# Causal multi-head attention plus quantised feed-forward product over four batches

A Trainium2 kernel in raw Bass, and a series of changes to it. Each change is traced through the code, then its result is given.

A prologue splits the QKV and output weights into fp16 high and low parts and quantises `w2` tile by tile, storing most of the results in DRAM. Each of the `B` batches then normalises and quantises `x`, forms the feed-forward part and stores it to `y_d`, builds `V`, and walks eight pairs of heads. For each pair, `pair_steps` gives the tensor, scalar, vector and gpsimd queues one common order of scores (`st`), value products (`pv`), projections and row maxima for the next pair, and output transposes. PSUM banks `WK`, `ST` and `PV` rotate. Counting semaphores such as `work_free`, `st_free`, `pv_full` and the DMA counters order all engines, and several of them begin with a starting increment from the vector queue.

## The inputs

The reference program's inputs, by name, type and shape:

~~~text
L0_attn_x: float32 [4, 1024, 1024]
L0_attn_W_qkv: float32 [3072, 1024]
L0_attn_b_qkv: float32 [3072]
L0_attn_W_out: float32 [1024, 1024]
L0_attn_b_out: float32 [1024]
L0_ffn_input2: float32 [1024, 1024]
L0_ffn_scale: float32 []
L0_ffn_scale1: float32 []
~~~

## The kernel

This version passes the check below. Parts that the changes do not touch are left out, as marked.

~~~python
import concourse.bass as bass
from concourse import mybir
from contextlib import ExitStack
B, S, H = 4, 1024, 1024
HEADS, D = 16, 64
PAIRS = HEADS // 2
T = 128
NT = S // T
CH = 512
VW = 2 * D + 2
ST_UNITS = [
    [(0, 0, 512)],
    [(1, 128, 384), (3, 384, 128)],
    [(2, 256, 256), (6, 768, 256)],
    [(0, 512, 512)], [(1, 512, 512)], [(2, 512, 512)], [(3, 512, 512)],
    [(4, 512, 512)],
    [(5, 640, 384), (7, 896, 128)],
]
MAX_UNITS = [
    [(0, 0, 128), (2, 0, 384)],
    [(1, 0, 256), (5, 512, 256)],
    [(3, 0, 512)],
    [(4, 0, 512)],
    [(4, 512, 128), (6, 512, 384)],
    [(5, 0, 512)],
# ... lines 26 to 29 left out
NU = len(ST_UNITS)
SEGS = 4
def block_at(kb, qt):
    for u, parts in enumerate(ST_UNITS):
        off = 0
        for k, q0, w in parts:
            if k == kb and q0 <= qt * T < q0 + w:
                return u, off + qt * T - q0
            off += w
    raise ValueError((kb, qt))
def pair_steps(with_next, first_pair=False):
    proj = [("proj", n, s) for n in range(4) for s in range(SEGS)] if with_next else []
    maxi = []
    if with_next:
        for h in range(2):
            maxi += [("max", h, u) for u in range(NU)] + [("mt", h, 0)]
    out = [("st", 0, 0), ("st", 0, 1)]
    att = [("st", 0, 2), ("st", 0, 3), ("st", 0, 4), ("pv", 0, 0), ("st", 0, 5), ("pv", 0, 1)]
    att += [("st", 0, 6), ("st", 0, 7), ("st", 0, 8), ("st", 1, 0), ("st", 1, 1), ("pv", 0, 2), ("pv", 0, 3)]
    att += [("st", 1, 2), ("st", 1, 3), ("st", 1, 4), ("pv", 1, 0), ("st", 1, 5), ("pv", 1, 1)]
    att += [("st", 1, 6), ("st", 1, 7), ("st", 1, 8)]
    tail = [("pv", 1, 2), ("pv", 1, 3)]
    while att or proj:
        if proj:
            out.append(proj.pop(0))
        if att:
            out.append(att.pop(0))
    k = 0
    for m in maxi:
        out.append(m)
        k += 1
        if tail and k in (2, 4, 6, 8):
            out.append(tail.pop(0))
    return out + tail + [("ot", 0, 0), ("ot", 1, 0), ("ot", 2, 0)]
OT_TILES = [(0, 3), (3, 3), (6, 2)]
W_PRO = 1 + 2 * 32
U_X, U_F, U_V = 3 * NT, 2 * NT, 2 * NT
U_NEXT = 4 + 2 * (NU + 1)
U_PAIR = U_NEXT + 3
AT_F = U_X
AT_V = AT_F + U_F
AT_P0 = AT_V + U_V
AT_PAIRS = AT_P0 + U_NEXT
AT_OUT = AT_PAIRS + (PAIRS - 1) * U_PAIR + 3
W_BATCH = AT_OUT + 2 * NT
assert U_PAIR % 3 == 0 and W_BATCH % 3 == 0
SHIFT = 32768.0
NEG = -1.0e30
def block_kernel(nc, x, w_qkv, b_qkv, w_out, b_out, w2, scale, scale1, out):
    fp32, f16, bf16 = mybir.dt.float32, mybir.dt.float16, mybir.dt.bfloat16
    u32 = mybir.dt.uint32
    ALU = mybir.AluOpType
    ACT = mybir.ActivationFunctionType
    AX = mybir.AxisListType
    wqk_d = nc.dram_tensor("wqk_split", (PAIRS, T, 4 * NT * T), f16, kind="Internal").ap()
    wv_d = nc.dram_tensor("wv_split", (NT, T, 2 * NT * T), f16, kind="Internal").ap()
    w2_d = nc.dram_tensor("w2_quantised", (NT, T, H), bf16, kind="Internal").ap()
    y_d = nc.dram_tensor("ffn_part", (B * NT, T, H), fp32, kind="Internal").ap()
# ... lines 88 to 90 left out
    with ctx:
        def sem(name):
            return ctx.enter_context(nc.semaphore(name))
        def small(name, shape, dt):
            return ctx.enter_context(nc.sbuf_tensor(name, shape, dt))
# ... lines 96 to 98 left out
        s_r = small("stack_region", [T, 8192], fp32)
        p_r = small("p_region", [T, NU * CH], fp32)
        o_r = small("ot_region", [T, 8192], fp32)
        wo_r = small("wo_region", [T, 8192], fp32)
# ... lines 103 to 109 left out
        pv_num = small("pv_num", [T, 2, 2, D], fp32)
        pv_rec = small("pv_rec", [T, 2, 2, 1], fp32)
        m_part = small("max_parts", [T, 2, NT, 2], fp32)
        m_neg = small("max_negated", [T, 2, NT], fp32)
# ... lines 114 to 116 left out
        V = v_r[:, :].bitcast(f16).rearrange("p (t h w) -> p t h w", t=NT, h=HEADS)
        wqk = w_r[:, :].bitcast(f16).rearrange("p (s q l k f) -> p s q l k f", s=2, q=2, l=2, k=NT)
        w2q = w_r[:, :].bitcast(bf16).rearrange("p (k n) -> p k n", k=NT)
        P = p_r[:, :].bitcast(f16).rearrange("p (u l q) -> p u l q", u=NU, l=2)
        xq = p_r[:, 0:4096].bitcast(bf16).rearrange("p (k t) -> p k t", k=NT)
        OT = o_r[:, :].bitcast(f16).rearrange("p (l g t) -> p l g t", l=2, g=PAIRS)
        WV = o_r[:, :].bitcast(f16).rearrange("p (g l k f) -> p g l k f", g=NT, l=2, k=NT)
        WO = wo_r[:, :].bitcast(f16).rearrange("p (l k n) -> p l k n", l=2, k=NT)
        stk = s_r[:, :].bitcast(f16).rearrange("p (r w t) -> p r w t", r=2, w=8)
        QA = [[stk[:, r, 2 * h, :] for h in range(2)] for r in range(2)]
        QB = [[stk[:, r, 2 * h + 1, :] for h in range(2)] for r in range(2)]
        KA = [[stk[:, r, 4 + h, :] for h in range(2)] for r in range(2)]
        KB = [[stk[:, r, 6 + h, :] for h in range(2)] for r in range(2)]
# ... lines 130 to 143 left out
        def s_(name, n=1):
            if name not in col:
                col[name] = (sum(w for _, w in col.values()), n)
            a, w = col[name]
            return sc[:, a:a + w]
        WK = [ctx.enter_context(nc.psum_tensor(f"work{i}", [T, CH], fp32)) for i in range(3)]
        ST = [ctx.enter_context(nc.psum_tensor(f"scores{i}", [T, CH], fp32)) for i in range(3)]
        PV = [ctx.enter_context(nc.psum_tensor(f"pv{i}", [T, CH], fp32)) for i in range(2)]
        work_full = sem("work_full")
        work_hi = sem("work_hi")
        work_free = sem("work_free")
        st_full = sem("st_full")
        st_exp = sem("st_exp")
        st_free = sem("st_free")
        pv_full = sem("pv_full")
        pv_half = sem("pv_half")
        pv_free = sem("pv_free")
        o_done = sem("o_done")
        m_ready = sem("m_ready")
        stage_dma = [sem(f"stage_dma{i}") for i in range(2)]
        m_dma = [sem(f"m_dma{i}") for i in range(2)]
# ... lines 165 to 167 left out
        y_dma = [sem(f"y_dma{i}") for i in range(2)]
        y_st = [sem(f"y_st{i}") for i in range(2)]
        out_st = [sem(f"out_st{i}") for i in range(2)]
        wv_dma, w2q_dma, bout_dma = sem("wv_dma"), sem("w2q_dma"), sem("bout_dma")
        raw_dma = [sem(f"raw_dma{i}") for i in range(4)]
        misc_dma = sem("misc_dma")
        w2_dma = sem("w2_dma")
        w2_st = sem("w2_st")
        wqk_st = [sem(f"wqk_st{i}") for i in range(2)]
        wv_st = [sem(f"wv_st{i}") for i in range(4)]
# ... lines 178 to 188 left out
        class Chain:
            def __init__(self, eng, s):
                self.eng, self.s, self.base, self.n = eng, s, 0, 0
            def step(self, ins):
                ins.then_inc(self.s, 1)
                self.n += 1
                self.eng.wait_ge(self.s, self.base + self.n)
        def until(eng, s, value):
            eng.wait_ge(s, value)
            eng.sem_inc(held, 1)
        block = ctx.enter_context(nc.Block())
        @block.sync
        def _(sp):
            sp.dma_start(ost[0:24, 0, :], b_qkv.rearrange("(a p) -> a p", p=T)).then_inc(misc_dma, 16)
            sp.dma_start(s_("scale"), scale.to_broadcast((T, 1))).then_inc(misc_dma, 16)
            sp.dma_start(s_("scale1"), scale1.to_broadcast((T, 1))).then_inc(misc_dma, 16)
            for g in range(4):
                src = w_qkv[g * 1024:(g + 1) * 1024, :] if g < 3 else w_out
                for i in range(NT):
                    sp.dma_start(raw[8 * g + i], src[i * T:(i + 1) * T, :]).then_inc(raw_dma[g], 16)
            with sp.Fori(0, NT) as t:
                until(sp, w2_st, 16 + t * 16)
                sp.dma_start(w2t[0], w2.rearrange("(k p) n -> k p n", p=T)[t, :, :]).then_inc(w2_dma, 16)
                until(sp, q_done, t + 1)
                sp.dma_start(w2_d[t, :, :], w2b[0]).then_inc(w2_st, 16)
            for p in range(PAIRS):
                sp.wait_ge(work_free, 3 + 17 + 6 * p + 4)
                sp.dma_start(wqk_d[p, :, :], w_r[:, 2048 * (p % 2):2048 * (p % 2) + 2048].bitcast(f16))\
                  .then_inc(wqk_st[p % 2], 16)
                sp.wait_ge(work_free, 3 + 17 + 6 * p + 6)
                sp.dma_start(wv_d[p, :, :], p_r[:, 1024 * (p % 4):1024 * (p % 4) + 1024].bitcast(f16))\
                  .then_inc(wv_st[p % 4], 16)
            sp.wait_ge(w2_st, 16 + 16 * NT)
            for q in wqk_st:
                sp.wait_ge(q, 16 * PAIRS // 2)
            for q in wv_st:
                sp.wait_ge(q, 16 * PAIRS // 4)
            def stacks(n, r, k):
                s, c = n % 2, slice((n % 2) * CH, (n % 2) * CH + CH)
                until(sp, work_free, k)
                for h in range(2):
                    hi, lo = stage[D * h:D * h + D, s, 0, :], stage[D * h:D * h + D, s, 1, :]
                    if n < 2:
                        todo = [(QA[r][h][0:D, c], hi), (QA[r][h][D:T, c], hi), (QB[r][h][0:D, c], lo)]
                    else:
                        todo = [(KA[r][h][0:D, c], hi), (KA[r][h][D:T, c], lo), (KB[r][h][0:D, c], hi)]
                    for dst, src in todo:
                        sp.dma_start(dst, src).then_inc(stage_dma[s], 16)
            def max_rows(h, r, k):
                until(sp, work_free, k)
                for part in range(2):
                    sp.dma_start(QB[r][h][D + part:D + part + 1, :], m_hl[:, h, part, :]).then_inc(m_dma[h], 16)
            with sp.Fori(0, B) as b:
                base = b * W_BATCH + W_PRO
                until(sp, work_full, base)
                sp.dma_start(o_r[:, :].bitcast(f16).rearrange("p (g n) -> p g n", g=NT),
                             wv_d.rearrange("g p n -> p g n")).then_inc(wv_dma, 16)
                sp.dma_start(w2q, w2_d.rearrange("k p n -> p k n")).then_inc(w2q_dma, 16)
                until(sp, out_st[0], 16 + b * 64)
                until(sp, out_st[1], 16 + b * 64)
                for t in range(NT):
                    if t >= 2:
                        until(sp, work_free, base + 3 + 3 * (t - 1))
                    sp.dma_start(xt[t % 2], x_t[b * NT + t, :, :]).then_inc(x_dma[t % 2], 16)
                until(sp, work_free, base + 3 + U_X)
                sp.dma_start(bout, b_out.rearrange("(a n) -> a n", a=1).to_broadcast((T, H)))\
                  .then_inc(bout_dma, 16)
                for t in range(NT):
                    if t >= 2:
                        until(sp, work_free, base + 3 + AT_F + 2 * (t - 1))
                    sp.dma_start(xt[t % 2], x_t[b * NT + t, :, :]).then_inc(xf_dma[t % 2], 16)
                    if t >= 1:
                        for half in range(2):
                            until(sp, work_free, base + 3 + AT_F + 2 * (t - 1) + half + 1)
                            sp.dma_start(y_d[b * NT + t - 1, :, half * CH:(half + 1) * CH], yst[half])\
                              .then_inc(y_st[half], 16)
                for half in range(2):
                    until(sp, work_free, base + 3 + AT_F + 2 * (NT - 1) + half + 1)
                    sp.dma_start(y_d[b * NT + NT - 1, :, half * CH:(half + 1) * CH], yst[half])\
                      .then_inc(y_st[half], 16)
                until(sp, work_full, base + AT_V)
                for s in range(2):
                    sp.dma_start(w_r[:, 2048 * s:2048 * s + 2048].bitcast(f16), wqk_d[s, :, :])\
                      .then_inc(w_dma[s], 16)
                for half in range(2):
                    until(sp, y_st[half], 16 + (b + 1) * NT * 16)
                for n in range(4):
                    stacks(n, 0, base + 3 + AT_P0 + n + 1)
                for h in range(2):
                    max_rows(h, 0, base + 3 + AT_P0 + 4 + (h + 1) * (NU + 1))
                def pair(p, r, with_next, load):
                    at = base + 3 + AT_PAIRS + p * U_PAIR
                    if load:
                        sp.dma_start(w_r[:, 2048 * r:2048 * r + 2048].bitcast(f16), wqk_d[p + 2, :, :])\
                          .then_inc(w_dma[r], 16)
                    if with_next:
                        until(sp, st_full, 1 + (b * PAIRS + p) * 2 * NU)
                        for n in range(4):
                            stacks(n, 1 - r, at + n + 1)
                        for h in range(2):
                            max_rows(h, 1 - r, at + 4 + (h + 1) * (NU + 1))
                with sp.Fori(0, PAIRS // 2 - 1) as j:
                    for r in range(2):
                        pair(2 * j + r, r, True, True)
                pair(PAIRS - 2, 0, True, False)
                until(sp, st_full, 1 + (b * PAIRS + PAIRS - 1) * 2 * NU)
                for t in range(NT):
                    if t >= 2:
                        until(sp, out_st[t % 2], 16 + b * 64 + 16 * (t // 2))
                    sp.dma_start(xt[t % 2], y_d[b * NT + t, :, :]).then_inc(y_dma[t % 2], 16)
                    if t >= 1:
                        until(sp, work_free, base + 3 + AT_OUT + 2 * t)
                        sp.dma_start(out_t[b * NT + t - 1, :, :], xt[(t - 1) % 2]).then_inc(out_st[(t - 1) % 2], 16)
                until(sp, work_free, base + 3 + AT_OUT + 2 * NT)
                sp.dma_start(out_t[b * NT + NT - 1, :, :], xt[1]).then_inc(out_st[1], 16)
            for s in range(2):
                until(sp, out_st[s], 16 + B * 64)
        @block.tensor
        def _(pe):
            def transposes(n, free, srcs, idt, out_of):
                pe.wait_ge(work_free, free)
                for i, s in enumerate(srcs):
                    ins = pe.transpose(out_of(i), s, idt)
                ins.then_inc(work_full, 1)
# ... lines 313 to 329 left out
            with pe.Fori(0, B) as b:
# ... lines 331 to 371 left out
                def proj(n, seg, s, k0, free):
                    bank = WK[(W_PRO + k0) % 3]
                    kind, c = n // 2, n % 2
                    if seg == 0:
                        pe.wait_ge(work_free, free + 1)
                    for k in range(seg * NT // SEGS, (seg + 1) * NT // SEGS):
                        for i, (lw, lx) in enumerate(((0, 0), (0, 1), (1, 0))):
                            ins = pe.matmul(bank[:, :], wqk[:, s, kind, lw, k, :],
                                            xs[:, lx, k, c * CH:(c + 1) * CH],
                                            start=(k == 0 and i == 0), stop=(k == NT - 1 and i == 2))
                    if seg == SEGS - 1:
                        ins.then_inc(work_full, 1)
# ... lines 384 to 397 left out
                def max_transpose(h, k0, free, ready):
                    bank = WK[(W_PRO + k0) % 3]
                    pe.wait_ge(work_free, free + 1)
                    pe.wait_ge(m_ready, ready)
                    pe.transpose(bank[0:NT, 0:T], m_neg[:, h, :], ident[:, :]).then_inc(work_full, 1)
# ... lines 403 to 415 left out
                def pair(p, r, with_next, turn):
# ... lines 417 to 420 left out
                    for kind, a, c in pair_steps(with_next):
                        if kind == "st":
                            if c == 0:
                                pe.wait_ge(m_dma[a], 32 + (gp + 1) * 32)
                            n = a * NU + c
                            bank = ST[n % 3]
                            pe.wait_ge(st_free, gp * 2 * NU + n + 1)
                            off = 0
                            for kb, q0, w in ST_UNITS[c]:
# ... lines 430 to 436 left out
                                off += w
                            ins.then_inc(st_full, 1)
                        elif kind == "pv":
                            n = a * 4 + c
                            head = 2 * p + a
                            bank = PV[n % 2]
                            pe.wait_ge(st_free, 3 + (gp * 2 + a) * NU + (3 if c < 2 else NU))
                            pe.wait_ge(pv_free, gp * 8 + n + 1)
                            for i in range(2):
                                qt = 2 * c + i
                                o = i * (2 * D + 1)
                                for kb in range(qt + 1):
# ... lines 449 to 452 left out
                                    ins = pe.matmul(bank[:, o:o + D + 1], P[:, u, 1, q:q + T],
                                                    V[:, kb, head, 0:D + 1], start=False, stop=(kb == qt),
                                                    skip_group_check=True)
                            ins.then_inc(pv_full, 1)
                        elif kind == "proj":
                            if a == 0 and c == 0:
# ... lines 459 to 462 left out
                        elif kind == "max":
                            if not waited:
                                for s in range(2):
                                    pe.wait_ge(stage_dma[s], 96 + (gp + 2) * 192)
                                waited = True
                            maxima(a, c, 1 - r, AT_PAIRS + k0, at + k0)
                            k0 += 1
                        elif kind == "mt":
                            max_transpose(a, AT_PAIRS + k0, at + k0, (gp + 1) * 2 + a + 1)
                            k0 += 1
                        elif kind == "ot":
                            if a == 0:
                                pe.wait_ge(o_done, 2 + (gp + 1) * 8)
                            t0, m = OT_TILES[a]
                            bank = WK[(W_PRO + AT_PAIRS + k0) % 3]
# ... lines 478 to 501 left out
        def _(act):
            act.wait_ge(sc_ready, 1)
            order = [(3, i) for i in range(8)]
            for p in range(PAIRS):
                order += [(0, p), (1, p), (2, p)]
            for i, (m, p) in enumerate(order):
                for g in range(2):
                    n = 1 + 2 * i + g
                    act.wait_ge(work_full, n + 1)
                    src = WK[n % 3][:, :].rearrange("p (k f) -> p k f", k=4)
                    if m == 3:
                        if i == 0 and g == 0:
                            act.wait_ge(w2_st, 16 + 16 * NT)
                        dst = WO[:, 0, 4 * g:4 * g + 4, p * T:(p + 1) * T]
                    elif m == 2:
                        if p >= 4:
                            act.wait_ge(wv_st[p % 4], 16 * (p // 4))
                        dst = wv_stage[:, p % 4, 0, 4 * g:4 * g + 4, :]
                    else:
                        if p >= 2:
                            act.wait_ge(wqk_st[p % 2], 16 * (p // 2))
                        dst = wqk[:, p % 2, m, 0, 4 * g:4 * g + 4, :]
                    act.activation(dst, src, ACT.Copy, scale=s_("w_s", 4)[:, m:m + 1]).then_inc(work_hi, 1)
            with act.Fori(0, B) as b:
                base = b * W_BATCH + W_PRO
                for t in range(NT):
                    for g in range(2):
                        n = W_PRO + 3 * t + g
                        act.wait_ge(work_full, base + 3 * t + g + 1)
                        act.activation(xs[:, 0, 4 * g:4 * g + 4, t * T:(t + 1) * T],
                                       WK[n % 3][:, :].rearrange("p (k f) -> p k f", k=4), ACT.Copy)\
                           .then_inc(work_hi, 1)
                for t in range(NT):
                    for half in range(2):
                        k0 = AT_V + 2 * t + half
                        act.wait_ge(work_full, base + k0 + 1)
                        act.activation(V[:, t, 8 * half:8 * half + 8, 0:D],
                                       WK[(W_PRO + k0) % 3][:, :].rearrange("p (h d) -> p h d", d=D),
                                       ACT.Copy, scale=s_("c_v")).then_inc(work_hi, 1)
                def proj(n, full, k0, gp, pair_col):
                    bank, s, kind = WK[(W_PRO + k0) % 3], n % 2, n // 2
                    act.wait_ge(work_full, full)
                    until(act, stage_dma[s], 96 + gp * 192 + (n // 2) * 96)
                    c = s_("c_q") if kind == 0 else s_("c_k")
                    bs = bias[:, kind, pair_col]
                    act.activation(stage[:, s, 0, :], bank[:, :], ACT.Identity, bias=bs, scale=c)
                    act.activation(bank[:, :], bank[:, :], ACT.Identity, bias=bs, scale=c).then_inc(work_hi, 1)
                def max_rows(h, full, k0, gp):
                    act.wait_ge(work_full, full)
                    act.wait_ge(m_dma[h], 32 + gp * 32)
                    act.activation(m_hl[:, h, 0, :], WK[(W_PRO + k0) % 3][0:NT, 0:T], ACT.Copy,
                                   scale=1.0 / SHIFT).then_inc(work_hi, 1)
                at = base + AT_P0
                for n in range(4):
                    proj(n, at + n + 1, AT_P0 + n, b * PAIRS, slice(0, 1))
                for h in range(2):
                    k0 = 4 + h * (NU + 1) + NU
                    max_rows(h, at + k0 + 1, AT_P0 + k0, b * PAIRS)
                def pair(p, r, with_next):
                    at = base + AT_PAIRS + p * U_PAIR
                    gp = b * PAIRS + p
                    k0 = 0
                    for kind, a, c in pair_steps(with_next):
                        if kind == "st":
                            n = a * NU + c
                            bank = ST[n % 3]
                            act.wait_ge(st_full, 1 + gp * 2 * NU + n + 1)
                            if c == 0:
                                act.wait_ge(pv_full, 2 + (gp * 2 + a) * 4)
                            if c == 2:
                                act.wait_ge(pv_full, 4 + (gp * 2 + a) * 4)
                            act.activation(P[:, c, 0, :], bank[:, :], ACT.Exp, scale=s_("e_s"))
                            act.activation(bank[:, :], bank[:, :], ACT.Exp, scale=s_("e_s")).then_inc(st_exp, 1)
                        elif kind == "pv":
                            n = a * 4 + c
                            act.wait_ge(pv_full, 4 + gp * 8 + n + 1)
                            act.wait_ge(pv_free, gp * 8 + n + 1)
                            src = PV[n % 2][:, 0:2 * (2 * D + 1)].rearrange("p (i w) -> p i w", i=2)
                            act.activation(pv_lo[:, n % 2, :, :], src[:, :, D + 1:2 * D + 1], ACT.Copy)\
                               .then_inc(pv_half, 1)
                        elif kind == "proj":
                            if c == SEGS - 1:
                                nxt = p + 1
                                proj(a, at + k0 + 1, AT_PAIRS + k0, gp + 1, slice(nxt, nxt + 1)
                                     if isinstance(nxt, int) else bass.ds(nxt, 1))
                                k0 += 1
                        elif kind == "max":
                            k0 += 1
                        elif kind == "mt":
                            max_rows(a, at + k0 + 1, AT_PAIRS + k0, gp + 1)
                            k0 += 1
                        elif kind == "ot":
                            t0, m = OT_TILES[a]
                            until(act, work_full, at + k0 + 1)
                            cp = slice(p, p + 1) if isinstance(p, int) else bass.ds(p, 1)
                            act.activation(OT[:, 0, p, t0 * T:(t0 + m) * T],
                                           WK[(W_PRO + AT_PAIRS + k0) % 3][:, 0:m * T], ACT.Identity,
                                           bias=bias[:, 2, cp]).then_inc(work_hi, 1)
                            k0 += 1
                with act.Fori(0, PAIRS // 2 - 1) as j:
                    for r in range(2):
                        pair(2 * j + r, r, True)
                pair(PAIRS - 2, 0, True)
                pair(PAIRS - 1, 1, False)
        HI_PRO = 64
        HI_X, HI_V, HI_NEXT = 2 * NT, 2 * NT, 6
        HI_PAIR = HI_NEXT + 3
        HI_BATCH = HI_X + HI_V + HI_NEXT + (PAIRS - 1) * HI_PAIR + 3
        @block.vector
        def _(v):
            me = Chain(v, dve)
            def quantise_dve(k, src, scale_ap, y, m, q):
                me.step(v.tensor_scalar(y, src, scale_ap, None, ALU.mult))
                me.step(v.tensor_scalar(m.bitcast(u32), y.bitcast(u32), 0x7F800000, None, ALU.bitwise_and))
                v.tensor_scalar(m, m, 2.0 ** -6, 1.5 * 2.0 ** 20, ALU.max, ALU.mult).then_inc(q_m, 1)
                v.wait_ge(q_q, k)
                v.tensor_scalar(y, q, 2.0 ** 119 * 1.125, 0.0, ALU.mult, ALU.mult).then_inc(q_z, 1)
            v.memset(m_part[:, :, :, :], NEG)
            v.sem_inc(work_free, 3)
            v.sem_inc(st_free, 3)
            v.sem_inc(st_full, 1)
            v.sem_inc(w2_st, 16)
            for i in range(2):
                v.sem_inc(out_st[i], 16)
                v.sem_inc(y_st[i], 16)
            v.sem_inc(pv_full, 4)
            v.sem_inc(pv_free, 2)
            v.sem_inc(stage_dma[0], 96)
            v.sem_inc(stage_dma[1], 96)
            v.sem_inc(m_dma[0], 32)
            v.sem_inc(m_dma[1], 32)
            rmx = s_("rmx", 8)
            mx = s_("mx", 7)
# ... lines 635 to 655 left out
            me.step(v.tensor_scalar(ew.bitcast(u32), g[:, 0:4].bitcast(u32), 0x7F800000, None, ALU.bitwise_and))
            def power(dst, src, e):
                return v.tensor_scalar(dst.bitcast(u32), src.bitcast(u32), -1.0, float((254 + e) << 23),
                                       ALU.mult, ALU.add)
            ss = s_("ss", 3)
# ... lines 661 to 672 left out
            v.wait_ge(misc_dma, 48)
            me.step(v.reciprocal(e1, s_("scale")))
            me.step(v.reciprocal(e2, s_("scale1")))
            me.step(v.tensor_tensor(s_("c_f"), e1, e2, ALU.mult))
            me.n_pro = me.n
# ... lines 678 to 685 left out
            for i, (m, p) in enumerate(order):
                for g2 in range(2):
# ... lines 688 to 695 left out
                    v.wait_ge(work_hi, n)
                    v.scalar_tensor_tensor(out=lo, in0=src, scalar=s_("w_s", 4)[:, m:m + 1], in1=hi,
                                           op0=ALU.mult, op1=ALU.subtract).then_inc(work_free, 1)
            stats = s_("stats", 12)
# ... lines 700 to 704 left out
            PER_X = 5
            with v.Fori(0, B) as b:
# ... lines 707 to 709 left out
                for t in range(NT):
# ... lines 711 to 713 left out
                    me.step(v.bn_stats(stats[:, 6:12], a[:, CH:H]))
                    v.sem_inc(held, 1)
                    me.step(v.bn_aggr(s_("mv", 2), stats))
                    v.tensor_scalar(s_("var"), s_("mv", 2)[:, 1:2], 1e-5, None, ALU.add).then_inc(var_ready, 1)
# ... lines 718 to 733 left out
                     .then_inc(work_free, 1)
                for t in range(NT):
                    v.wait_ge(xb_ready, b * NT + t + 1)
                    for half in range(2):
                        k0 = AT_F + 2 * t + half
                        v.wait_ge(work_full, base + k0 + 1)
                        v.wait_ge(y_st[half], 16 + (b * NT + t) * 16)
                        v.scalar_tensor_tensor(out=yst[half], in0=WK[(W_PRO + k0) % 3][:, :],
                                               scalar=s_("c_f"), in1=xt[t % 2][:, half * CH:(half + 1) * CH],
                                               op0=ALU.mult, op1=ALU.add).then_inc(work_free, 1)
                for t in range(NT):
                    for half in range(2):
                        k0 = AT_V + 2 * t + half
# ... lines 747 to 752 left out
                def proj(n, k0, hi_n):
                    v.wait_ge(work_hi, hi_n)
                    v.tensor_tensor(stage[:, n % 2, 1, :], WK[(W_PRO + k0) % 3][:, :], stage[:, n % 2, 0, :],
                                    ALU.subtract).then_inc(work_free, 1)
                def maxima(h, u, k0, full):
                    v.wait_ge(work_full, full)
                    off = 0
                    for qt, k, w in MAX_UNITS[u]:
                        ins = v.tensor_reduce(m_part[:, h, qt, k // CH:k // CH + 1],
                                              WK[(W_PRO + k0) % 3][:, off:off + w], AX.X, ALU.max)
                        off += w
                    ins.then_inc(work_free, 1)
                    if u == NU - 1:
                        v.wait_ge(work_free, full + 3)
                        v.tensor_reduce(m_neg[:, h, :], m_part[:, h, :, :], AX.X, ALU.max,
                                        negate=True).then_inc(m_ready, 1)
                def max_rows(h, k0, hi_n):
                    v.wait_ge(work_hi, hi_n)
                    v.scalar_tensor_tensor(out=m_hl[:, h, 1, :], in0=WK[(W_PRO + k0) % 3][0:NT, 0:T],
                                           scalar=1.0 / SHIFT, in1=m_hl[:, h, 0, :],
                                           op0=ALU.mult, op1=ALU.subtract).then_inc(work_free, 1)
# ... lines 774 to 777 left out
                for h in range(2):
                    for u in range(NU):
                        k0 = 4 + h * (NU + 1) + u
                        maxima(h, u, AT_P0 + k0, at + k0 + 1)
                    max_rows(h, AT_P0 + 4 + h * (NU + 1) + NU, h0 + 4 + h + 1)
                def pair(p, r, with_next):
                    at = base + AT_PAIRS + p * U_PAIR
                    hn = h0 + HI_NEXT + p * HI_PAIR
                    gp = b * PAIRS + p
                    k0 = his = 0
                    for kind, a, c in pair_steps(with_next):
                        if kind == "st":
                            n = a * NU + c
                            v.wait_ge(st_exp, gp * 2 * NU + n + 1)
                            v.tensor_tensor(P[:, c, 1, :], ST[n % 3][:, :], P[:, c, 0, :],
                                            ALU.subtract).then_inc(st_free, 1)
                        elif kind == "pv":
                            n = a * 4 + c
                            src = PV[n % 2][:, 0:2 * (2 * D + 1)].rearrange("p (i w) -> p i w", i=2)
                            v.wait_ge(o_done, gp * 8 + n + 1)
                            v.wait_ge(pv_half, gp * 8 + n + 1)
                            v.reciprocal(pv_rec[:, n % 2, :, :], src[:, :, D:D + 1])
                            v.tensor_tensor(pv_num[:, n % 2, :, :], src[:, :, 0:D], pv_lo[:, n % 2, :, :],
                                            ALU.add).then_inc(pv_free, 1)
                        elif kind == "proj":
                            if c == SEGS - 1:
                                his += 1
                                proj(a, AT_PAIRS + k0, hn + his)
                                k0 += 1
                        elif kind == "max":
                            maxima(a, c, AT_PAIRS + k0, at + k0 + 1)
                            k0 += 1
                        elif kind == "mt":
                            his += 1
                            max_rows(a, AT_PAIRS + k0, hn + his)
                            k0 += 1
                        elif kind == "ot":
                            his += 1
                            t0, m = OT_TILES[a]
                            v.wait_ge(work_hi, hn + his)
                            cp = slice(p, p + 1) if isinstance(p, int) else bass.ds(p, 1)
                            v.scalar_tensor_tensor(out=OT[:, 1, p, t0 * T:(t0 + m) * T],
                                                   in0=WK[(W_PRO + AT_PAIRS + k0) % 3][:, 0:m * T],
                                                   scalar=bias[:, 2, cp], in1=OT[:, 0, p, t0 * T:(t0 + m) * T],
                                                   op0=ALU.add, op1=ALU.subtract).then_inc(work_free, 1)
                            k0 += 1
# ... lines 824 to 837 left out
        def _(g):
            me = Chain(g, pool)
            g.sem_inc(o_done, 2)
            g.memset(s_("half"), -0.5).then_inc(consts, 1)
            me.step(g.memset(ident[:, :], 0.0))
            g.affine_select(out=ident[:, :], in_=ident[:, :], compare_op=ALU.not_equal, fill=1.0, base=0,
                            pattern=[[-1, T]], channel_multiplier=1).then_inc(consts, 1)
            me.step(g.memset(identb[:, :], 0.0))
            g.affine_select(out=identb[:, :], in_=identb[:, :], compare_op=ALU.not_equal, fill=1.0, base=0,
                            pattern=[[-1, T]], channel_multiplier=1).then_inc(consts, 1)
            me.step(g.memset(maskb[:, :], 0.0))
            g.affine_select(out=maskb[:, :], in_=maskb[:, :], compare_op=ALU.is_ge, fill=NEG, base=0,
                            pattern=[[-1, T]], channel_multiplier=1).then_inc(consts, 2)
            g.wait_ge(mx_ready, 1)
            g.partition_all_reduce(s_("g", 7), s_("mx", 7), T, bass.bass_isa.ReduceOp.max).then_inc(gmax, 1)
            def quantise_pool(k, y, m, q, dst):
                g.wait_ge(q_m, k)
                me.step(g.tensor_tensor(y, y, m, ALU.add))
                g.tensor_tensor(q, y, m, ALU.subtract).then_inc(q_q, 1)
                g.wait_ge(q_z, k)
                g.tensor_tensor(dst, q, y, ALU.add).then_inc(q_done, 1)
            n_pro = me.n
            with g.Fori(0, NT) as t:
                me.base, me.n = n_pro + t, 0
                g.wait_ge(w2_st, 16 + t * 16)
                quantise_pool(t + 1, w2y, w2m, w2q32, w2b[0])
            with g.Fori(0, B) as b:
                base = b * W_BATCH + W_PRO
                me.base, me.n = n_pro + NT + b * NT, 0
                for t in range(NT):
                    g.wait_ge(var_ready, b * NT + t + 1)
                    g.tensor_tensor(s_("rstd"), s_("var"), s_("half"), ALU.pow).then_inc(rstd_ready, 1)
                    g.wait_ge(work_full, base + 3 * t)
                    quantise_pool(NT + b * NT + t + 1, qy, qm, qq, xqt)
                g.wait_ge(bout_dma, (b + 1) * 16)
                for t in range(NT):
                    g.wait_ge(xf_dma[t % 2], b * 64 + 16 * (t // 2 + 1))
                    g.tensor_tensor(xt[t % 2], xt[t % 2], bout, ALU.add).then_inc(xb_ready, 1)
                def pair(p, r, with_next):
                    gp = b * PAIRS + p
                    for kind, a, c in pair_steps(with_next):
                        if kind == "pv":
                            n = a * 4 + c
                            g.wait_ge(pv_free, 2 + gp * 8 + n + 1)
                            if n == 0:
                                g.wait_ge(work_full, base + AT_PAIRS + p * U_PAIR)
                            dst = ost[:, 2 * c:2 * c + 2, a * D:(a + 1) * D]
                            g.tensor_tensor(dst, pv_num[:, n % 2, :, :],
                                            pv_rec[:, n % 2, :, :].to_broadcast((T, 2, D)),
                                            ALU.mult).then_inc(o_done, 1)
                with g.Fori(0, PAIRS // 2 - 1) as j:
                    for r in range(2):
                        pair(2 * j + r, r, True)
                pair(PAIRS - 2, 0, True)
                pair(PAIRS - 1, 1, False)
_INS = ['L0_attn_x', 'L0_attn_W_qkv', 'L0_attn_b_qkv', 'L0_attn_W_out', 'L0_attn_b_out',
        'L0_ffn_input2', 'L0_ffn_scale', 'L0_ffn_scale1']
_OUTS = [((B, S, H), 'float32')]
def kernel(**inputs):
# ... lines 897 to 902 left out
    for name in _INS:
# ... lines 904 to 907 left out
        args.append(nc.dram_tensor(f"in_{name}_dram", a.shape, _mybir.dt.from_np(a.dtype), kind="ExternalInput").ap())
    for i, (shape, dtype) in enumerate(_OUTS):
        dt = _mybir.dt.from_np(_np.dtype(dtype))
        args.append(nc.dram_tensor(f"out_{i}_dram", shape, dt, kind="ExternalOutput").ap())
# ... lines 912 to 916 left out
~~~

## The check

Each version is built for the chip and then run in the instruction-level simulator with its race detector on. The run must end, and the outputs must be finite and agree with the reference within bounds. A version can fail by a data race (a PSUM bank conflict among them), a semaphore race, a deadlock, NaN or inf, wrong values, a read of memory that it has not written, or a refusal by the build. The simulator fills memory that was never written with NaN and refuses most reads of bytes that still belong to an earlier tile.

## Change 1, to the kernel above

~~~diff
--- before.py
+++ after.py
@@ -207,7 +207,7 @@
                 for i in range(NT):
                     sp.dma_start(raw[8 * g + i], src[i * T:(i + 1) * T, :]).then_inc(raw_dma[g], 16)
             with sp.Fori(0, NT) as t:
-                until(sp, w2_st, 16 + t * 16)
+                until(sp, w2_st, t * 16)
                 sp.dma_start(w2t[0], w2.rearrange("(k p) n -> k p n", p=T)[t, :, :]).then_inc(w2_dma, 16)
                 until(sp, q_done, t + 1)
                 sp.dma_start(w2_d[t, :, :], w2b[0]).then_inc(w2_st, 16)
@@ -218,7 +218,7 @@
                 sp.wait_ge(work_free, 3 + 17 + 6 * p + 6)
                 sp.dma_start(wv_d[p, :, :], p_r[:, 1024 * (p % 4):1024 * (p % 4) + 1024].bitcast(f16))\
                   .then_inc(wv_st[p % 4], 16)
-            sp.wait_ge(w2_st, 16 + 16 * NT)
+            sp.wait_ge(w2_st, 16 * NT)
             for q in wqk_st:
                 sp.wait_ge(q, 16 * PAIRS // 2)
             for q in wv_st:
~~~

The change lowers by 16 the two values of `w2_st` that the sync queue waits for, in the `w2` loop and after the weight stores, while the vector queue's starting increment of 16 stays. Two things are to be checked: whether each load into `w2t[0]` starts only after earlier users of those bytes have finished, and whether every store to `w2_d` has landed before the load into `w2q` reads it.

In trip t the sync queue loads `w2t[0]`, passes `until(sp, q_done, t + 1)` and only then stores. `quantise_pool` raises `q_done` after `g.wait_ge(q_m, k)`, and `quantise_dve` raises `q_m` after the `me.step` that reads its `src`. The load of trip t + 1 therefore stands behind the reading of tile t, whatever `w2_st` shows. In trip 0 the dropped 16 came from `v.sem_inc(w2_st, 16)`, which follows only a memset of `m_part`, so it covered no user of `w2t[0]`.

With 16 to start, `w2_st` is 128 = `16 * NT` after seven of the eight stores, so the lowered wait does not cover the last one. The scalar queue still waits for 144 before its first `order` step. The vector queue frees each of the 64 steps behind `v.wait_ge(work_hi, n)`. By then the sync queue has passed `work_free` at 3 + 17 + 42 + 6 = 68, which is 3 plus `W_PRO` = 65. The load into `w2q` follows that wait, behind all eight stores.

Verdict: it passes the check.

Result: the version passed the check.

## Change 2, on top of change 1

~~~diff
--- before.py
+++ after.py
@@ -16,6 +16,7 @@
     [(4, 512, 512)],
     [(5, 640, 384), (7, 896, 128)],
 ]
+MASKED = {0: (0, 1, 512), 1: (0, 2, 384), 2: (0, 2, 256), 7: (0, 1, 512), 8: (0, 2, 384)}
 MAX_UNITS = [
     [(0, 0, 128), (2, 0, 384)],
     [(1, 0, 256), (5, 512, 256)],
@@ -244,8 +245,8 @@
                 sp.dma_start(o_r[:, :].bitcast(f16).rearrange("p (g n) -> p g n", g=NT),
                              wv_d.rearrange("g p n -> p g n")).then_inc(wv_dma, 16)
                 sp.dma_start(w2q, w2_d.rearrange("k p n -> p k n")).then_inc(w2q_dma, 16)
-                until(sp, out_st[0], 16 + b * 64)
-                until(sp, out_st[1], 16 + b * 64)
+                until(sp, out_st[0], b * 64)
+                until(sp, out_st[1], b * 64)
                 for t in range(NT):
                     if t >= 2:
                         until(sp, work_free, base + 3 + 3 * (t - 1))
@@ -271,7 +272,7 @@
                     sp.dma_start(w_r[:, 2048 * s:2048 * s + 2048].bitcast(f16), wqk_d[s, :, :])\
                       .then_inc(w_dma[s], 16)
                 for half in range(2):
-                    until(sp, y_st[half], 16 + (b + 1) * NT * 16)
+                    until(sp, y_st[half], (b + 1) * NT * 16)
                 for n in range(4):
                     stacks(n, 0, base + 3 + AT_P0 + n + 1)
                 for h in range(2):
@@ -282,7 +283,7 @@
                         sp.dma_start(w_r[:, 2048 * r:2048 * r + 2048].bitcast(f16), wqk_d[p + 2, :, :])\
                           .then_inc(w_dma[r], 16)
                     if with_next:
-                        until(sp, st_full, 1 + (b * PAIRS + p) * 2 * NU)
+                        until(sp, st_full, (b * PAIRS + p) * 2 * NU)
                         for n in range(4):
                             stacks(n, 1 - r, at + n + 1)
                         for h in range(2):
@@ -291,10 +292,10 @@
                     for r in range(2):
                         pair(2 * j + r, r, True, True)
                 pair(PAIRS - 2, 0, True, False)
-                until(sp, st_full, 1 + (b * PAIRS + PAIRS - 1) * 2 * NU)
+                until(sp, st_full, (b * PAIRS + PAIRS - 1) * 2 * NU)
                 for t in range(NT):
                     if t >= 2:
-                        until(sp, out_st[t % 2], 16 + b * 64 + 16 * (t // 2))
+                        until(sp, out_st[t % 2], b * 64 + 16 * (t // 2))
                     sp.dma_start(xt[t % 2], y_d[b * NT + t, :, :]).then_inc(y_dma[t % 2], 16)
                     if t >= 1:
                         until(sp, work_free, base + 3 + AT_OUT + 2 * t)
@@ -302,7 +303,7 @@
                 until(sp, work_free, base + 3 + AT_OUT + 2 * NT)
                 sp.dma_start(out_t[b * NT + NT - 1, :, :], xt[1]).then_inc(out_st[1], 16)
             for s in range(2):
-                until(sp, out_st[s], 16 + B * 64)
+                until(sp, out_st[s], B * 64)
         @block.tensor
         def _(pe):
             def transposes(n, free, srcs, idt, out_of):
@@ -511,7 +512,7 @@
                     src = WK[n % 3][:, :].rearrange("p (k f) -> p k f", k=4)
                     if m == 3:
                         if i == 0 and g == 0:
-                            act.wait_ge(w2_st, 16 + 16 * NT)
+                            act.wait_ge(w2_st, 16 * NT)
                         dst = WO[:, 0, 4 * g:4 * g + 4, p * T:(p + 1) * T]
                     elif m == 2:
                         if p >= 4:
@@ -565,16 +566,16 @@
                         if kind == "st":
                             n = a * NU + c
                             bank = ST[n % 3]
-                            act.wait_ge(st_full, 1 + gp * 2 * NU + n + 1)
+                            act.wait_ge(st_full, gp * 2 * NU + n + 1)
                             if c == 0:
+                                act.wait_ge(pv_full, (gp * 2 + a) * 4)
+                            if c == 2:
                                 act.wait_ge(pv_full, 2 + (gp * 2 + a) * 4)
-                            if c == 2:
-                                act.wait_ge(pv_full, 4 + (gp * 2 + a) * 4)
                             act.activation(P[:, c, 0, :], bank[:, :], ACT.Exp, scale=s_("e_s"))
                             act.activation(bank[:, :], bank[:, :], ACT.Exp, scale=s_("e_s")).then_inc(st_exp, 1)
                         elif kind == "pv":
                             n = a * 4 + c
-                            act.wait_ge(pv_full, 4 + gp * 8 + n + 1)
+                            act.wait_ge(pv_full, 2 + gp * 8 + n + 1)
                             act.wait_ge(pv_free, gp * 8 + n + 1)
                             src = PV[n % 2][:, 0:2 * (2 * D + 1)].rearrange("p (i w) -> p i w", i=2)
                             act.activation(pv_lo[:, n % 2, :, :], src[:, :, D + 1:2 * D + 1], ACT.Copy)\
@@ -619,12 +620,7 @@
             v.memset(m_part[:, :, :, :], NEG)
             v.sem_inc(work_free, 3)
             v.sem_inc(st_free, 3)
-            v.sem_inc(st_full, 1)
-            v.sem_inc(w2_st, 16)
-            for i in range(2):
-                v.sem_inc(out_st[i], 16)
-                v.sem_inc(y_st[i], 16)
-            v.sem_inc(pv_full, 4)
+            v.sem_inc(pv_full, 2)
             v.sem_inc(pv_free, 2)
             v.sem_inc(stage_dma[0], 96)
             v.sem_inc(stage_dma[1], 96)
@@ -737,7 +733,7 @@
                     for half in range(2):
                         k0 = AT_F + 2 * t + half
                         v.wait_ge(work_full, base + k0 + 1)
-                        v.wait_ge(y_st[half], 16 + (b * NT + t) * 16)
+                        v.wait_ge(y_st[half], (b * NT + t) * 16)
                         v.scalar_tensor_tensor(out=yst[half], in0=WK[(W_PRO + k0) % 3][:, :],
                                                scalar=s_("c_f"), in1=xt[t % 2][:, half * CH:(half + 1) * CH],
                                                op0=ALU.mult, op1=ALU.add).then_inc(work_free, 1)
@@ -859,7 +855,7 @@
             n_pro = me.n
             with g.Fori(0, NT) as t:
                 me.base, me.n = n_pro + t, 0
-                g.wait_ge(w2_st, 16 + t * 16)
+                g.wait_ge(w2_st, t * 16)
                 quantise_pool(t + 1, w2y, w2m, w2q32, w2b[0])
             with g.Fori(0, B) as b:
                 base = b * W_BATCH + W_PRO
~~~

The change drops the starting increments of `st_full`, `w2_st`, `out_st` and `y_st`, cuts that of `pv_full` to 2, lowers waits on them, and adds a table, `MASKED`. Two things are to be checked: whether every wait on these semaphores matches its new starting value, and whether the scalar queue's `pv_full` waits keep each unit of `P` until the matmuls reading it have finished.

Eight stores of 16 feed `w2_st`, against `t * 16` and `16 * NT`. Each `out_st` gains 64 a batch, against `b * 64`, `b * 64 + 16 * (t // 2)` and `B * 64`. Each `y_st` gains `NT * 16` a batch, against `(b * NT + t) * 16` and `(b + 1) * NT * 16`. Scores add 18 a pair to `st_full`, against multiples of 18 and `gp * 2 * NU + n + 1`. From zero, every value is the exact count of the events it names.

Units 0 and 1 hold query columns below 512, which only `pv` steps 0 and 1 read. `pv_full` starts at 2. With X = `gp * 2 + a`, the wait 4X at `c == 0` means 4X - 2 steps, so steps 0 and 1 of the preceding head are done. At `c == 2`, 2 + 4X means all its four steps, before units 2 to 8 change. For X = 0 the start of 2 meets both values. At a `pv` step, `2 + gp * 8 + n + 1` asks for that step's own matmuls. The increment sits on a step's last matmul, and the Trainium skill's TensorE page says matmuls complete in program order, so each unit is kept until read.

Verdict: it passes the check.

Result: the version passed the check.

## Change 3, on top of change 2

~~~diff
--- before.py
+++ after.py
@@ -16,7 +16,6 @@
     [(4, 512, 512)],
     [(5, 640, 384), (7, 896, 128)],
 ]
-MASKED = {0: (0, 1, 512), 1: (0, 2, 384), 2: (0, 2, 256), 7: (0, 1, 512), 8: (0, 2, 384)}
 MAX_UNITS = [
     [(0, 0, 128), (2, 0, 384)],
     [(1, 0, 256), (5, 512, 256)],
@@ -790,9 +789,10 @@
                         elif kind == "pv":
                             n = a * 4 + c
                             src = PV[n % 2][:, 0:2 * (2 * D + 1)].rearrange("p (i w) -> p i w", i=2)
+                            v.wait_ge(pv_full, 2 + gp * 8 + n + 1)
                             v.wait_ge(o_done, gp * 8 + n + 1)
+                            v.reciprocal(pv_rec[:, n % 2, :, :], src[:, :, D:D + 1])
                             v.wait_ge(pv_half, gp * 8 + n + 1)
-                            v.reciprocal(pv_rec[:, n % 2, :, :], src[:, :, D:D + 1])
                             v.tensor_tensor(pv_num[:, n % 2, :, :], src[:, :, 0:D], pv_lo[:, n % 2, :, :],
                                             ALU.add).then_inc(pv_free, 1)
                         elif kind == "proj":
~~~

The change moves the vector queue's reciprocal into `pv_rec` ahead of the `pv_half` wait, puts a `pv_full` wait before it, and deletes the table `MASKED`. Two things are to be checked: whether the `pv_full` value is reached only once the matmuls into that `PV` bank have finished, and whether the reciprocal and the scalar queue's copy into `pv_lo` can safely read that bank unordered.

The tensor queue attaches `ins.then_inc(pv_full, 1)` to the last matmul of a `pv` step, and the Trainium skill's TensorE page states that matmuls complete in program order. `pv_full` starts at 2, so `2 + gp * 8 + n + 1` asks for n + 1 steps of the pair. When it is reached, `PV[n % 2]` is complete.

The scalar queue waits for that same value and for `pv_free`, then reads columns D + 1 onward of the bank into `pv_lo`. The vector queue waits for it and for `o_done`, then reads column D for the reciprocal. At gp = 0, n = 0, `pv_free` and `o_done` need 1 and both start at 2, so one increment of `pv_full` to 3 releases both readers.

`pv_half`, which the scalar copy raises, is waited for only after the reciprocal. Two engines thus read `PV[0]` on all 128 partitions unordered. The columns differ, but the skill's PSUM page says two engines on one bank and quadrant collide, reads against reads included, without arbitration. The two reads race.

Verdict: it fails with a data race.

Result: the version failed with a data race.

~~~text
PsumBankConflict: PSUM bank conflict (core 0): DVE READ(pv0) and the earlier Activation READ(pv0) both use PSUM bank 6, partitions 0-31, and nothing orders them: the earlier instruction is Activation instruction #119 and engine DVE is only synchronized with Activation instructions through #118. Two engines may not access one 2048-byte PSUM bank within the same 32-partition quadrant at the same time, reads included and whether or not their bytes overlap (here partitions 0-127 on Activation and 0-127 on DVE): the bank is one single-ported RAM per partition and the hardware does not arbitrate. On trn2 the NEFF runs to completion and NRT reports TRAINIUM_NC_ERROR_TYPE_PSUM_COLLISION (NRT_EXEC_COMPLETED_WITH_ERR, code 1004), a colliding read can return corrupted data and a colliding Activation or DVE write is mostly dropped; measured for every pairing of a PE write, an Activation read or write and a DVE read or write in one block, clean across quadrants and across banks. Order the two with a semaphore wait, or put them on different banks. (neuron-cc's scheduler fences such pairs, in a pass concourse does not run; Tile serializes the accesses to each PSUM bank.)
[cut]
~~~

## Change 4, on top of change 2

~~~diff
--- before.py
+++ after.py
@@ -45,11 +45,9 @@
         for h in range(2):
             maxi += [("max", h, u) for u in range(NU)] + [("mt", h, 0)]
     out = [("st", 0, 0), ("st", 0, 1)]
-    att = [("st", 0, 2), ("st", 0, 3), ("st", 0, 4), ("pv", 0, 0), ("st", 0, 5), ("pv", 0, 1)]
-    att += [("st", 0, 6), ("st", 0, 7), ("st", 0, 8), ("st", 1, 0), ("st", 1, 1), ("pv", 0, 2), ("pv", 0, 3)]
-    att += [("st", 1, 2), ("st", 1, 3), ("st", 1, 4), ("pv", 1, 0), ("st", 1, 5), ("pv", 1, 1)]
-    att += [("st", 1, 6), ("st", 1, 7), ("st", 1, 8)]
-    tail = [("pv", 1, 2), ("pv", 1, 3)]
+    att = [("st", 0, u) for u in range(2, NU)] + [("st", 1, 0), ("pv", 0, 0), ("pv", 0, 1), ("st", 1, 1)]
+    att += [("pv", 0, 2), ("pv", 0, 3)] + [("st", 1, u) for u in range(2, NU)]
+    tail = [("pv", 1, 0), ("pv", 1, 1), ("pv", 1, 2), ("pv", 1, 3)]
     while att or proj:
         if proj:
             out.append(proj.pop(0))
@@ -156,6 +154,7 @@
         st_full = sem("st_full")
         st_exp = sem("st_exp")
         st_free = sem("st_free")
+        masked = sem("masked")
         pv_full = sem("pv_full")
         pv_half = sem("pv_half")
         pv_free = sem("pv_free")
~~~

The change reorders the steps in `pair_steps`, so that head 0's scores all precede its `pv` steps and head 1's `pv` steps all join the tail, and declares a semaphore `masked`. Two things are to be checked: whether each unit of `P` is read by head 0's `pv` matmuls before head 1's scores overwrite it, and whether every engine's waits can be met in the new order.

Units 0 and 1 hold only query columns below 512, read by `pv` steps 0 and 1; steps 2 and 3 read units 2 to 8. Before rewriting unit 0 for head 1, the scalar queue waits for `pv_full` at 8gp + 4. With the start of 2 that is 8gp + 2 steps, so `("pv", 0, 0)` and `("pv", 0, 1)` are done. Before unit 2 it waits for 8gp + 6, all four. The vector half follows through `st_exp`. Each unit is read before it changes.

`("st", 1, 0)` now precedes those two steps, so the scalar queue waits there for later tensor work. That score needs `st_free` 18gp + 10, seven units of head 0 beyond the start of 3. The two steps need three units, and `pv_free` 8gp + 1 and 8gp + 2, which with the start of 2 concern the previous pair only. `("proj", 2, 0)`, which stands in front of them, needs the `WK` bank of the unit before this pair. All are vector entries before `("st", 1, 0)`, so `pv_full` reaches 8gp + 4. `("pv", 0, 2)` needs `pv_free` 8gp + 3, given at `("pv", 0, 0)`. Head 1's tail follows all its scores, and the next pair's `pv_full` waits name earlier entries.

Verdict: it passes the check.

Result: the version passed the check.

## Change 5, to the kernel above

~~~diff
--- before.py
+++ after.py
@@ -291,10 +291,10 @@
                     for r in range(2):
                         pair(2 * j + r, r, True, True)
                 pair(PAIRS - 2, 0, True, False)
-                until(sp, st_full, 1 + (b * PAIRS + PAIRS - 1) * 2 * NU)
+                until(sp, st_full, (b * PAIRS + PAIRS - 1) * 2 * NU)
                 for t in range(NT):
                     if t >= 2:
-                        until(sp, out_st[t % 2], 16 + b * 64 + 16 * (t // 2))
+                        until(sp, out_st[t % 2], b * 64 + 16 * (t // 2))
                     sp.dma_start(xt[t % 2], y_d[b * NT + t, :, :]).then_inc(y_dma[t % 2], 16)
                     if t >= 1:
                         until(sp, work_free, base + 3 + AT_OUT + 2 * t)
@@ -302,7 +302,7 @@
                 until(sp, work_free, base + 3 + AT_OUT + 2 * NT)
                 sp.dma_start(out_t[b * NT + NT - 1, :, :], xt[1]).then_inc(out_st[1], 16)
             for s in range(2):
-                until(sp, out_st[s], 16 + B * 64)
+                until(sp, out_st[s], B * 64)
         @block.tensor
         def _(pe):
             def transposes(n, free, srcs, idt, out_of):
~~~

The change lowers three sync-queue waits, one on `st_full` by 1 and two on `out_st` by 16, and leaves the starting increments as they are. Two things are to be checked: whether the `st_full` value implies that all earlier readers of the bytes loaded through `xt` have finished, and whether each `out_st` value is reached only once the stores from `xt` that it stands for have landed.

The sync queue reaches the `st_full` wait after `pair(PAIRS - 2, 0, True, False)`, whose last `max_rows` waits in `work_free` for the first `4 + 2 * (NU + 1)` = 24 units of that pair. The last is head 1's `mt`, which `pair_steps` places behind `("st", 1, 8)`. The Trainium skill's TensorE page says matmuls complete in program order, so all 18 scores have finished and the missing count loses nothing.

Each `out_st` starts at 16 through `v.sem_inc(out_st[i], 16)` and gains 16 per store, four stores a batch. At b = 0, t = 2 the loop waits for 16, which the start alone meets. The store it skips only reads `xt[0]`, ahead on the same queue. The skill's DMA page says that within one engine's queue an earlier descriptor has finished reading when a later one completes; both transfers are 128-partition tiles, split over the engines alike.

The closing loop waits for `B * 64` = 256. Sixteen stores bring each semaphore to 16 + 256, so 256 is reached after fifteen. These are the sync queue's last lines: the program can end with the last store on each semaphore in flight and its increments never waited for.

Verdict: it fails with a semaphore race.

Result: the version failed with a semaphore race.

~~~text
SemaphoreRace: The program ends on core 0 but no engine of the core is ordered after these semaphore increments. Wait for each on core 0 before the program ends (a plain Pool drain also waits for Pool's own DMAs):
  semaphore $125 out_st0: SP (I-738) (incremented it to 272)
  semaphore $126 out_st1: SP (I-743) (incremented it to 272)
~~~

## Change 6, to the kernel above

~~~diff
--- before.py
+++ after.py
@@ -737,7 +737,7 @@
                     for half in range(2):
                         k0 = AT_F + 2 * t + half
                         v.wait_ge(work_full, base + k0 + 1)
-                        v.wait_ge(y_st[half], 16 + (b * NT + t) * 16)
+                        v.wait_ge(y_st[half], (b * NT + t) * 16)
                         v.scalar_tensor_tensor(out=yst[half], in0=WK[(W_PRO + k0) % 3][:, :],
                                                scalar=s_("c_f"), in1=xt[t % 2][:, half * CH:(half + 1) * CH],
                                                op0=ALU.mult, op1=ALU.add).then_inc(work_free, 1)
@@ -859,7 +859,7 @@
             n_pro = me.n
             with g.Fori(0, NT) as t:
                 me.base, me.n = n_pro + t, 0
-                g.wait_ge(w2_st, 16 + t * 16)
+                g.wait_ge(w2_st, t * 16)
                 quantise_pool(t + 1, w2y, w2m, w2q32, w2b[0])
             with g.Fori(0, B) as b:
                 base = b * W_BATCH + W_PRO
~~~

The change lowers by 16 the vector queue's `y_st[half]` wait before it writes `yst[half]` and the gpsimd queue's `w2_st` wait before `quantise_pool`; the starting increments stay. Two things are to be checked: whether the previous store from `yst[half]` to `y_d` has landed before that buffer is rewritten, and whether the previous store from `w2b[0]` to `w2_d` has landed before `quantise_pool` rewrites it.

`y_st[half]` starts at 16 through `v.sem_inc(y_st[i], 16)`, and each store from `yst[half]` adds 16. In batch 0 the wait before writing tile t is now 16t, which with the start asks for t - 1 stores. At t = 1 it is 16, met with no store landed.

The sync queue issues tile 0's store from `yst[0]` behind `work_free` at `base + 3 + AT_F + 1`, the vector queue's own write of tile 0. At t = 1 that queue also waits for `xb_ready` at 2, which needs the load of `xt[1]`, issued ahead of that store, and for `work_full`, which says a bank is filled. All can hold while the store still reads `yst[0]`, so `scalar_tensor_tensor` overwrites it under the DMA.

For `w2b[0]`, `quantise_pool` opens with `g.wait_ge(q_m, k)` at t + 1, raised after `quantise_dve` has read tile t. The sync queue loads tile t behind `until(sp, w2_st, 16 + t * 16)`, after t stores have landed. That place holds; the race is on `yst[0]`.

Verdict: it fails with a data race.

Result: the version failed with a data race.

~~~text
RaceCondition: Single-core race (core 0)
WRITE(stack_region) without proper synchronization with prior op READ(stack_region) that updates y_st0 to 32, but this WRITE only waited on y_st0 >= 0. The prior op is SDMA packets on HWDGE queue of SP (qSPDynamicHW) engines 0,1,2,3,4,5,6,7,8,9,10,11,12,13,14,15 (#80 on engine 0).
Prior Instruction I-263 :  SP DMACopy out=[dt.float32@ffn_part_set:R[SP_tmp_176][[1024, 128], [1, 512]], R64[SP_bcreg1_lo:SP_bcreg1_hi]] in=[dt.float32@stack_region_set+5120:[[8192, 128], [1, 512]], R64[SP_bcreg1_lo:SP_bcreg1_hi]] queue=qSPDynamicHW mode=Copy oob_is_err=True cce_op=AluOpType.bypass single_packet=False ant_dge_precooked=True  update:S[y_st0]+=16
[cut]
~~~
